# A change to a kernel

A Trainium2 kernel in raw Bass. Each change is traced through the code before it is run; then its result is given, and at the end why.

## The inputs

From the reference program:

~~~python
kernel_name = 'mk_metaformer_d2_conv_nchw256_r4_e4d76e'
~~~

The reference program's inputs, by name, type and shape:

~~~text
x: float32 [8, 64, 24, 24]
L0_conv_w11: float32 [32, 64]
L0_conv_g1: float32 [32]
L0_conv_b1: float32 [32]
L0_conv_m1: float32 [32]
L0_conv_v1: float32 [32]
L0_conv_w12: float32 [64, 496]
L0_conv_g2: float32 [64]
L0_conv_b2: float32 [64]
L0_conv_m2: float32 [64]
L0_conv_v2: float32 [64]
L0_conv_wfc: float32 [64, 128]
L0_conv_bfc: float32 [64]
L0_ffn_Wr: float32 [64, 8]
L0_ffn_br: float32 [8]
L0_ffn_W1: float32 [8, 64, 128]
L0_ffn_b1: float32 [8, 128]
L0_ffn_W2: float32 [8, 128, 64]
L0_ffn_b2: float32 [8, 64]
L0_ffn_gamma: float32 [64]
L0_ffn_beta: float32 [64]
L1_conv_w: float32 [64, 64, 3, 3]
L1_ffn_Wg: float32 [64, 8]
L1_ffn_bg: float32 [8]
L1_ffn_W1: float32 [8, 64, 256]
L1_ffn_b1: float32 [8, 256]
L1_ffn_W2: float32 [8, 256, 64]
L1_ffn_b2: float32 [8, 64]
~~~

## The kernel

This version passes the check below. Parts that the changes do not touch are left out, as marked.

~~~python
from contextlib import ExitStack
import numpy as np
import concourse.bass as bass
from concourse import mybir
BATCH, CH, HT, WD = 8, 64, 24, 24
PIX = HT * WD
MID = 32
EXP = 8
F0 = 128
F1 = 256
HID = F1 // 128
PAIRS = BATCH // 2
COLS = PAIRS * PIX
BANK = 384
TILE = 128
NT = COLS // TILE
NCH = COLS // BANK
CT = BANK // TILE
GROUPS = 2
GCH = NCH // GROUPS
GCOLS = COLS // GROUPS
GTILES = NT // GROUPS
GN = 2 * GTILES
PIECES = 4
PIECE = BANK // PIECES
STATS = 3
STAT = BANK // STATS
HALFPIX = PIX // 2
ROWS = HT // 2
GT = 4
TAPS = 9
PADW = WD + 2
PADN = (HT + 2) * PADW
CAPACITY = -(-BATCH * PIX * 5 // (4 * EXP))
UNITS = EXP * HID
TEAM = 2
TEAMS = EXP // TEAM
BLOCKS = F1 // 64
# ... lines 39 to 41 left out
ALU = mybir.AluOpType
ACT = mybir.ActivationFunctionType
AX = mybir.AxisListType.X
EARLY = {
# ... lines 46 to 53 left out
LATE = {
# ... lines 55 to 57 left out
def places(table):
    out, at = {}, 0
    for name, n in table.items():
        out[name] = (at, at + n)
        at += n
    return out, at
def chunk(c):
    return slice(c * BANK, (c + 1) * BANK)
def tiles(c):
    return range(CT * c, CT * (c + 1))
def chunks_for(p):
    return -(-(p + 1) * PIX // BANK)
def chunks_under(q):
    return -(-(SPANS[q][0] + SPANS[q][1]) // BANK)
def images_for(c):
    return -(-(c + 1) * BANK // PIX)
def images_in(c):
    return c * BANK // PIX
def pieces(c):
    out, a = [], c * BANK
    while a < (c + 1) * BANK:
        p, y0 = a // PIX, a % PIX // WD
        ny = min(HT - y0, ((c + 1) * BANK - a) // WD)
        out.append((p, y0, ny))
        a += ny * WD
    return out
RT_SUM, RT_L1, RT_SOFT1, RT_PICKED, RT_L2, RT_IDX, RT_DIFF, RT_WD, RT_WB, RT_WDT, RT_B2 = 1, 3, 5, 11, 12, 13, 15, 21, 22, 23, 24
GT_LOGITS, GT_APART, GT_ALL = 1, 9, 18
GATE_PIECES = 4
FAR = 3e38
SPANS = [(0, 512), (512, 512), (1024, 512), (1536, 512), (2048, 256)]
STEPS = len(SPANS) * TEAMS * BLOCKS
RING = 2
HELD = 4
BOTH_FROM = 7
GATE_LOADS = [[(0, 2), (2, 4), (4, 8)]] + [[(0, 8)]] * (len(SPANS) - 1)
LN_BANK = [[6, 7, 5, 0, 1, 6], [7, 6, 7, 6, 7, 5]]
BATCHES = [[[0], [1, 2], [3, 4, 5]], [[0, 1, 2], [3, 4], [5]]] + [[[0, 1, 2], [3, 4, 5]]] * 3
ROWS_AT = [0, 3, 6, 6, 6]
SUMS_BANK = [[6, 7, 0], [7, 6, 5]]
AMP_BANK = [2, 3]
Y_BANK = [4, 0]
FC_BANK = [5, 1]
SLOTS = 8
TURNED_BANK = [5, 7]
GROUP_BANK = [0, 6]
CONV_PAIR = [1, 2, 3, 3]
LOGIT_BANK = [5, 6]
TURN_BANK = [6, 7]
def batch_of(i, c):
    return next(b for b, cs in enumerate(BATCHES[i]) if c in cs)
ROOTED = [(0, 0), (0, 1), (0, 2), (1, 0), (1, 1), (1, 2), (2, 1), (3, 0), (3, 1), (4, 0)]
def rooted_by(i, b):
    return len([k for k in range(b + 1) if (i, k) in ROOTED])
def sums_bank(i, b):
    return SUMS_BANK[i][b] if i < 2 else ln_bank(i, BATCHES[i][b][1])
def same_bank(i, c):
    return max([k for k in range(c) if ln_bank(i, k) == ln_bank(i, c)], default=None)
def ln_bank(i, c):
    if (i, c) == (3, 2):
        return GROUP_BANK[1]
    return LN_BANK[i][c] if i < 2 else GROUP_BANK[c // GCH] + (c % GCH + i) % 2
def second_mixture():
    at = [(q, g, b) for q in range(len(SPANS)) for g in range(TEAMS) for b in range(BLOCKS)]
    out = [("hidden", *at[n]) for n in range(2)]
    for n in range(0, STEPS, 2):
        out += [("hidden", *at[k]) for k in range(n + 2, min(n + 4, STEPS))] + [("down", *at[k]) for k in (n, n + 1)]
    return out
ORDER = {
# ... lines 127 to 143 left out
        l1 0, l1 1, products 0 3, amplify 3, products 1 3, fc 0, fc 1, amplify 4, l1 2, l1 3, products 2 3, amplify 5, products 3 3, fc 2, fc 3, moments 1 0,
        moments 1 1, moments 1 2, l1 4, l1 5, root 1 0, products 4 3, products 5 3, fc 4, fc 5, moments 1 3, moments 1 4, moments 1 5, root 1 1, root 1 2,
        router, select 0, hidden0 0, select_scaled 0, hidden0 1, hidden0 2, hidden0 3, select 1, hidden0 4, select_scaled 1, hidden0 5, hidden0 6, hidden0 7,
        hidden0 8, hidden0 9, moments 2 0, moments 2 1, moments 2 2, hidden0 10, hidden0 11, hidden0 12, hidden0 13, hidden0 14, hidden0 15, table 0,
        moments 3 0, square 3 1, square 3 2, copy 3 1, copy 3 2, moments 2 3, root 3 0, moments 2 4, moments 2 5, root 2 1, moments 4 0, square 3 3,
        moments 4 1, square 4 2, copy 4 2, copy 3 3, root 4 0, moments 3 4, moments 3 5, root 3 1, table 1, mix 3, gate 0 2, mix 7, moments 4 3, moments 4 4,
        moments 4 5, mix 10, gate 1 2, mix 60,
    """,
    "DVE": """
        root 0 0, constants, spread 0 0, root 0 1, spread 0 1, spread 0 2, l1 0, root 0 2, shifted 0, shifted 1, shifted 2, shifted 3, spread 0 3, spread 0 4,
        l1 1, shifted 4, shifted 5, spread 0 5, shifted 6, shifted 7, shifted 8, shifted 9, spread_l1 0, l1 2, shifted 10, shifted 11, shifted 12, shifted 13,
        shifted 14, shifted 15, shifted 16, shifted 17, shifted 18, shifted 19, shifted 20, l1 3, shifted 21, shifted 22, shifted 23, spread_l1 1, shifted 24,
        shifted 25, fc 0, fc 1, l1 4, shifted 26, shifted 27, shifted 28, shifted 29, shifted 30, shifted 31, shifted 32, spread_l1 2, spread_l1 3, shifted 33,
        shifted 34, shifted 35, shifted 36, shifted 37, fc 2, shifted 38, shifted 39, shifted 40, l1 5, shifted 41, shifted 42, shifted 43, shifted 44,
        shifted 45, shifted 46, shifted 47, root 1 0, fc 3, spread_l1 4, spread 1 0, spread_l1 5, spread 1 1, spread 1 2, fc 4, fc 5, center_w2, root 1 1, root 1 2,
        spread 1 3, spread 1 4, spread 1 5, router, down0 0 1, down0 1 1, root 2 0, spread 2 0, spread 2 1, spread 2 2, down0 2 1, down0 3 1, root 3 0, spread 3 0, spread 3 1, spread 3 2, root 2 1, conv 0, spread 2 3,
        spread 2 4, conv 1, spread 2 5, root 4 0, spread 4 0, spread 4 1, spread 4 2, root 3 1, gate 0 0, gate 0 1, gate 0 2, gate 0 3, turn_all 0,
        spread 3 3, spread 3 4, spread 3 5, conv 2, mix 1, conv 3, mix 1, root 4 1, mix 1, spread 4 3, spread 4 4, spread 4 5, mix 1, gate 1 0, gate 1 1,
        gate 1 2, gate 1 3, mix 1, turn_all 1, mix 15,
    """,
}
def order(engine):
    mix = iter([step for step in second_mixture()
                if engine == "PE" or (engine == "ACT" and step[0] == "hidden")
                or (engine == "DVE" and step[0] == "down" and step[3] == BLOCKS - 1)])
    out = []
    for entry in ORDER[engine].split(","):
        name, *at = entry.split() or [""]
        at = [int(a) for a in at]
        if name == "mix":
            out += [next(mix) for _ in range(at[0])]
        elif name:
            out.append((name, *at))
    return out
def build(nc, x, early_in, mix0_in, late_in, gates_hbm, out):
# ... lines 179 to 182 left out
    with ctx:
        def sb(name, shape, dt=F32):
            return ctx.enter_context(nc.sbuf_tensor(name, shape, dt))
        def sem(name):
            return ctx.enter_context(nc.semaphore(name))
# ... lines 188 to 190 left out
        def E(name, rows=128):
            return early[0:rows, at_e[name][0]:at_e[name][1]]
        def M(name, rows=128):
            return mix0[0:rows, at_m[name][0]:at_m[name][1]]
        def L(name, rows=128):
            return late[0:rows, at_l[name][0]:at_l[name][1]]
        X = sb("X", [128, COLS])
        D = sb("D", [128, COLS])
        Q = sb("Q", [128, COLS])
        N = sb("N", [128, COLS])
# ... lines 201 to 206 left out
        fill = sb("fill", [128, 128])
        eps = sb("eps", [128, 2])
        bnw = sb("bnw", [128, 8])
        unread = sb("unread", [128, 1])
        amp = sb("amp", [128, NCH, 2, BANK])
        amp_flat = amp[:, :, :, :].rearrange("p c h n -> p (c h n)")
        moved = sb("moved", [128, SLOTS, 2, BANK])
        rl1 = sb("rl1", [32 * PIECES, PIECE])
        rl1sq = sb("rl1sq", [32 * PIECES, 2, PIECE])
        h1 = sb("h1", [128, 4, PIX])
        gram = h1[:, :, 0:BANK]
        yraw = sb("yraw", [128, COLS])
        w1sel = sb("w1sel", [128, PAIRS, 2, F0])
        h0 = amp_flat[:, 0:COLS].rearrange("p (s n) -> p s n", s=4)
        tmp = [D[:, 0:512], D[:, 512:1024]]
        w2sum = sb("w2sum", [128, EXP + 1])
        imsum = sb("imsum", [128, 2, PAIRS])
        msum = sb("msum", [128, 2, BATCH])
        r8 = sb("r8", [8, 16, 8])
# ... lines 226 to 247 left out
        PS = ctx.enter_context(nc.psum_tensor("PS", [128, 8, 512], F32))
        def pair(k, n=BANK, lo=0, hi=128):
            return PS[lo:hi, 2 * k:2 * k + 2, 0:n]
        def psum(bank):
            return PS[:, bank, 0:BANK]
        def cols(t, c):
            return t[:, chunk(c)]
        def icols(t, p, lo=0, hi=128):
            return t[lo:hi, p * PIX:(p + 1) * PIX].rearrange("p (j n) -> p j n", j=2)
        def two(t):
            return t.rearrange("p (j n) -> p j n", j=2)
        x_in = [sem(f"x_in{i}") for i in range(PAIRS)]
        first_ld, rows_ld, early_ld, mix0_ld, late_ld = sem("first_ld"), sem("rows_ld"), sem("early_ld"), sem("mix0_ld"), sem("late_ld")
# ... lines 261 to 264 left out
        root = sem("root")
        rows_zero, sel_zero, sel_done = sem("rows_zero"), sem("sel_zero"), sem("sel_done")
        LN = [{k: sem(f"ln{i}_{k}") for k in
               ("centered", "squared", "copied", "summed", "rooted", "inverted", "spread", "normed")}
              for i in range(5)]
        amp_mm, amp_done = sem("amp_mm"), sem("amp_done")
        moved_in = [sem(f"moved_in{i}") for i in range(SLOTS)]
        moved_sw = [sem(f"moved_sw{i}") for i in range(SLOTS)]
        l1_mm, l1_max, l1_inv, l1_sq, l1_bc = sem("l1_mm"), sem("l1_max"), sem("l1_inv"), sem("l1_sq"), sem("l1_bc")
        turned_mm, gram_done, y_mm, y_copied = sem("turned_mm"), sem("gram_done"), sem("y_mm"), sem("y_copied")
        y_scaled, y_act, fc_mm, x1_done = sem("y_scaled"), sem("y_act"), sem("fc_mm"), sem("x1_done")
        rt, rt_pe, rt_act = sem("rt"), sem("rt_pe"), sem("rt_act")
        w2_less = sem("w2_less")
        sel_w1, sel_w1p, sel_w2, sel_b1 = sem("sel_w1"), sem("sel_w1p"), sem("sel_w2"), sem("sel_b1")
        sel_w2p, sel_b1p = sem("sel_w2p"), sem("sel_b1p")
        f0_mm, f0_act, f0_out, f0_res = sem("f0_mm"), sem("f0_act"), sem("f0_out"), sem("f0_res")
        x2_done = sem("x2_done")
        img0 = sem("img0")
        conv_mm, x3_done = sem("conv_mm"), sem("x3_done")
# ... lines 284 to 290 left out
        def down_bank(m):
            return 6 if m >= BOTH_FROM and m % 2 else 4
        def ring(n):
            return (n + 1) % RING
        def hid(n, half):
            return h2[n // 2 % 2][:, 2 * (n % 2) + half, :]
        def hidden0_pair(n):
            return (0, 1, 3)[n % 3] if n < 8 else (1, 3)[n % 2]
        ov = out.rearrange("(h p) c y z -> h c p (y z)", h=2)
        xv = x.rearrange("(h p) c y z -> p h c (y z)", h=2)
        def landed_by(n):
            return 32 * ((n // GT + 1) // 2)
        def shift_group(queue, landed, c, t, parts):
            n = GT * c + t
            queue.wait_ge(amp_done, 2 * c + 2)
            if n >= SLOTS:
                queue.wait_ge(gram_done, 2 * (n - SLOTS) + 2)
            for s in parts:
                d = shift_of(t, s)
                rows = MID // 2 if d == MID // 2 else MID
                queue.dma_start(moved[MID * s:MID * s + rows, n % SLOTS, :, :], amp[64 * (s // 2) + d:64 * (s // 2) + d + rows, c, :, :]).then_inc(landed[n % SLOTS], 16)
        block = ctx.enter_context(nc.Block())
        @block.sync
        def _(sp):
            sp.dma_start(early[:, 0:at_e["stat_rows"][0]], early_in[:, 0:at_e["stat_rows"][0]]).then_inc(first_ld, 16)
            for p in range(1, PAIRS):
                sp.dma_start(X[0:64, p * PIX:(p + 1) * PIX], xv[p, 0]).then_inc(x_in[p], 16)
                if p == 1:
                    sp.dma_start(early[:, at_e["stat_rows"][0]:at_e["l1_sum"][0]], early_in[:, at_e["stat_rows"][0]:at_e["l1_sum"][0]]).then_inc(rows_ld, 16)
            sp.dma_start(early[:, at_e["l1_sum"][0]:], early_in[:, at_e["l1_sum"][0]:]).then_inc(early_ld, 16)
            sp.dma_start(mix0[:, :], mix0_in).then_inc(mix0_ld, 16)
            for c in range(NCH):
# ... lines 323 to 326 left out
            def gates_to_hbm(g):
                sp.wait_ge(gT_done, 3 * (g + 1))
                dst = gates_hbm[:, GCOLS * g:GCOLS * (g + 1)].rearrange("e (q k n) -> k e q n", q=3, k=3)
                for k in range(3):
                    sp.dma_start(dst[k], gT[32 * k:32 * k + 2 * EXP]).then_inc(gates_out[g], 16)
                sp.wait_ge(gates_out[g], 48)
            def gates_over_channels(q):
                a, n = SPANS[q]
                for k, (e0, e1) in enumerate(GATE_LOADS[q]):
                    for half in range(2):
                        src = gates_hbm[EXP * half + e0:EXP * half + e1, a:a + n].unsqueeze(0).to_broadcast([64, e1 - e0, n])
                        sp.dma_start(gB[q % 2][64 * half:64 * half + 64, e0:e1, 0:n], src).then_inc(gB_in[q][k], 16)
            def store(q):
                a, n = SPANS[q]
                sp.wait_ge(o_add, EXP * (q + 1))
                count = 0
                for p in range(a // PIX, -(-(a + n) // PIX)):
                    lo, hi = max(a, p * PIX), min(a + n, (p + 1) * PIX)
                    for half in range(2):
                        if half == 0 or q < len(SPANS) - 1:
                            sp.dma_start(ov[half][:, p, lo - p * PIX:hi - p * PIX], X[64 * half:64 * half + 64, lo:hi]).then_inc(stored, 16)
                        count += 1
                return count
# ... lines 350 to 362 left out
        def _(pe):
# ... lines 364 to 398 left out
            def unread(n):
                bank, read, count = spare[-1]
                pe.wait_ge(filled, 1)
                pe.wait_ge(read, count)
                for _ in range(n):
                    pe.matmul(PS[:, bank, BANK:BANK + 128], fill[:, :], fill[:, :], start=len(spare) == 1, stop=True, skip_group_check=True)
            def warm(n):
                pe.wait_ge(filled, 1)
                pe.wait_ge(first_ld, 16)
                pe.wait_ge(amp_done, 2 * NCH)
                for _ in range(n):
                    pe.matmul(PS[:, AMP_BANK[1], 0:256], fill[:, :], early[:, 0:256], start=True, stop=True, skip_group_check=True)
            def root_(i, b):
# ... lines 412 to 420 left out
                for k in range(STATS):
                    for j, c in enumerate(cs):
                        a = c * BANK + k * STAT
                        mm = pe.matmul(PS[32 * j:32 * j + 32, bank, BANK:BANK + STAT], mean[:, k], Q[:, a:a + STAT],
                                       start=k == 0, stop=k == STATS - 1, skip_group_check=True)
                mm.then_inc(LN[i]["summed"], 1)
            def spread(i, c):
                b = batch_of(i, c)
                cs = BATCHES[i][b]
                if (i, c) == (0, 0):
                    pe.wait_ge(rows_zero, 1)
                    pe.wait_ge(sel_done, GCH)
                pe.wait_ge(LN[i]["inverted"], b + 1)
                if i != 2:
                    pe.wait_ge(LN[i]["copied"], cs[-1] + 1)
                if (i, c) == (2, GCH):
                    pe.wait_ge(LN[3]["normed"], GCH)
                if i == 3 and c >= GCH:
                    pe.wait_ge(gT_done, 3)
# ... lines 440 to 442 left out
                for k in range(STATS):
                    mm = pe.matmul(PS[:, ln_bank(i, c), k * STAT:(k + 1) * STAT], stat_sel[:, cs.index(c), k],
                                   rows[:, ROWS_AT[i] + b, :], start=True, stop=True, skip_group_check=True)
                mm.then_inc(LN[i]["spread"], 1)
            def amplify(c):
                pe.wait_ge(rows_ld, 16)
                pe.wait_ge(LN[0]["normed"], c + 1)
                if c > 0:
                    pe.wait_ge(amp_done, 2 * c)
                    pe.wait_ge(l1_max, c)
                for half in range(2):
                    q = slice(64 * half, 64 * half + 64)
                    pe.matmul(psum(AMP_BANK[half]), E("w11")[q], N[q, chunk(c)], start=True, stop=True).then_inc(amp_mm, 1)
            def l1(c):
                pe.wait_ge(early_ld, 16)
                pe.wait_ge(amp_done, 2 * c + 2)
                w = E("l1_sum").rearrange("p (k m) -> p k m", k=PIECES)
                for half in range(2):
                    for k in range(PIECES):
                        mm = pe.matmul(PS[32 * k:32 * k + 32, AMP_BANK[0], BANK:BANK + PIECE], w[:, half], amp[:, c, half, k * PIECE:(k + 1) * PIECE],
                                       start=half == 0, stop=half == 1, skip_group_check=True)
                mm.then_inc(l1_mm, 1)
                if c == NCH - 1:
                    spare.append((AMP_BANK[0], l1_max, NCH))
            def turned(t):
                pe.wait_ge(early_ld, 16)
                pe.wait_ge(amp_done, 2)
                pe.wait_ge(LN[0]["normed"], 3)
                w = E("turned").rearrange("p (t m) -> p t m", t=GT)[:, t]
                for half in range(2):
                    if t:
                        pe.wait_ge(gram_done, 2 * (t - 1) + half + 1)
                    pe.matmul(psum(TURNED_BANK[half]), w, amp[:, 0, half, :], start=True, stop=True).then_inc(turned_mm, 1)
            def products(c, t):
                pe.wait_ge(gram_done, 8 * c + 2 * t + 2)
                if t == 0 and c == 1:
                    pe.wait_ge(LN[0]["normed"], 4)
                elif t == 0 and c > 1:
                    pe.wait_ge(y_copied, c - 1)
                w = E("w12").rearrange("p (t o) -> p t o", t=GT)[:, t]
                for half in range(2):
                    mm = pe.matmul(PS[64 * half:64 * half + 64, Y_BANK[c % 2], 0:BANK], w, gram[:, 2 * (t % 2) + half, :],
                                   start=t == 0, stop=t == GT - 1, skip_group_check=True)
                mm.then_inc(y_mm, 1)
                if t == GT - 1 and Y_BANK[c % 2] == spare[-1][0]:
                    spare.append((4, y_copied, c + 1))
            def spread_l1(c):
                pe.wait_ge(l1_sq, c + 1)
                if c == 0:
                    pe.wait_ge(gram_done, 2 * GT)
                if c < 2:
                    pe.wait_ge(LN[0]["normed"], (3, 5)[c])
                else:
                    pe.wait_ge(x1_done, c - 1)
                sel = E("half_rows").rearrange("p (k m) -> p k m", k=PIECES)
                for k in range(PIECES):
                    mm = pe.matmul(PS[:, FC_BANK[c % 2], k * PIECE:(k + 1) * PIECE], sel[:, k], rl1sq[:, c % 2, :], start=True, stop=True,
                                   skip_group_check=True)
                mm.then_inc(l1_bc, 1)
            def fc(c):
                pe.wait_ge(y_act, c + 1)
                pe.matmul(psum(FC_BANK[c % 2]), E("wfcx"), N[:, chunk(c)], start=True, stop=False)
                pe.matmul(psum(FC_BANK[c % 2]), E("wfcy"), yraw[:, chunk(c)], start=False, stop=True).then_inc(fc_mm, 1)
            def route_logits():
                pe.wait_ge(mix0_ld, 16)
                pe.wait_ge(rt, RT_SUM)
                for a in range(2):
                    mm = pe.matmul(PS[0:8, 4, 0:8], msum[:, a, :], M("wr"), start=a == 0, stop=a == 1)
                mm.then_inc(rt_pe, 1)
            def route_loads():
                pe.wait_ge(rt, RT_SOFT1)
                pe.matmul(PS[0:8, 4, 8:16], M("ones8", 8)[:, 0:8], r8[:, 4, :], start=True, stop=True).then_inc(rt_pe, 1)
            def route_picks():
                pe.wait_ge(rt, RT_PICKED)
                pe.matmul(PS[:, 4, 16:32], M("ones8", 8), pickd[:, 0, :, :].rearrange("p b c -> p (b c)"),
                          start=True, stop=True).then_inc(rt_pe, 1)
            def weights():
                pe.wait_ge(rt, RT_WD)
                pe.matmul(PS[:, 5, 32:48], M("ones8", 8), pickd[:, 1, :, :].rearrange("p b c -> p (b c)"),
                          start=True, stop=True)
                pe.matmul(PS[0:8, 5, 0:8], r8[:, 14, :], M("eye8", 8), start=True, stop=True,
                          skip_group_check=True).then_inc(rt_pe, 1)
            def bias():
                pe.wait_ge(rt, RT_WDT)
                pe.wait_ge(w2_less, 4)
                for half in range(2):
                    mm = pe.matmul(PS[64 * half:64 * half + 64, 5, 16:16 + PAIRS], M("b2", 8), wdT[:, PAIRS * half:PAIRS * half + PAIRS],
                                   start=True, stop=True, skip_group_check=True)
                mm.then_inc(rt_pe, 1)
            def hidden0(n):
                p, k = n // 4, n // 2 % 2
# ... lines 534 to 543 left out
                for j in range(2):
                    a = p * PIX + j * HALFPIX
                    for half in range(2):
# ... lines 547 to 549 left out
                        if j == 1:
                            mm.then_inc(f0_mm, 1)
                if n == 0:
                    spare.append((4, rt, RT_IDX))
# ... lines 554 to 594 left out
            def logits(g, k):
                pe.wait_ge(late_ld, 16)
                pe.wait_ge(x3_done, PAIRS // GROUPS * (g + 1))
                pe.wait_ge(LN[4]["normed"], GCH * (g + 1) if g else k + 1)
                for t in tiles(GCH * g + k):
                    n = 2 * (t - GTILES * g)
                    mm = pe.matmul(PS[:, LOGIT_BANK[g], EXP * n:EXP * (n + 2)], N[:, t * TILE:(t + 1) * TILE], L("wg"), start=True, stop=True)
                if k == GCH - 1:
                    mm.then_inc(lg_mm, 1)
            def turn_all(g):
                pe.wait_ge(gt, GT_ALL * (g + 1))
                if g == 0:
                    pe.wait_ge(LN[3]["copied"], NCH)
                else:
                    pe.wait_ge(LN[4]["normed"], NCH)
                for t in range(GTILES):
                    mm = pe.matmul(PS[32 * (t % 3):32 * (t % 3) + 32, TURN_BANK[g], t // 3 * TILE:(t // 3 + 1) * TILE],
                                   gw_flat[:, 2 * EXP * t:2 * EXP * (t + 2)], E("ident"), start=True, stop=True, skip_group_check=True)
                mm.then_inc(gT_mm, 3)
# ... lines 614 to 631 left out
            def down(q, g, b):
# ... lines 633 to 647 left out
                for r in range(TEAM):
                    rows = slice(64 * r, 64 * r + 64)
                    for half in range(2):
                        mm = pe.matmul(PS[64 * half:64 * half + 64, down_bank(m) + r, 0:w], L("w2")[rows, u:u + CH],
                                       hid(n, half)[rows, 0:w], start=b == 0, stop=b == BLOCKS - 1, skip_group_check=True)
                mm.then_inc(f1_out, 1)
            part = {"center": center, "root": root_, "spread": spread, "amplify": amplify, "l1": l1, "turned": turned,
                    "products": products, "spread_l1": spread_l1, "fc": fc, "route_logits": route_logits, "route_loads": route_loads,
# ... lines 656 to 662 left out
        def _(act):
            def load_table(function):
                act.activation(unread[:, :], eps[:, 0:1], function)
            def constants():
                for p in range(PAIRS):
                    act.dma_start(X[64:128, p * PIX:(p + 1) * PIX], xv[p, 1]).then_inc(x_in[p], 16)
                act.wait_ge(epsset, 1)
                load_table(ACT.Sqrt)
                act.wait_ge(first_ld, 16)
                act.activation(bnw[:, 0:1], E("bn1")[:, 3:4], ACT.Sqrt, bias=eps[:, 1:2]).then_inc(bn_a, 1)
                act.activation(bnw[:, 4:5], E("bn2")[:, 3:4], ACT.Sqrt, bias=eps[:, 1:2]).then_inc(bn_a, 1)
            def moments(i, c):
                if i == 2:
                    act.wait_ge(f0_res, images_for(c))
                    act.activation(cols(Q, c), cols(D, c), ACT.Square).then_inc(LN[2]["squared"], 1)
                    return
                square(i, c)
                copy(i, c)
            def square(i, c):
                act.wait_ge(LN[i]["centered"], c + 1)
                act.activation(cols(Q, c), psum(ln_bank(i, c)), ACT.Square).then_inc(LN[i]["squared"], 1)
            def copy(i, c):
                act.wait_ge(LN[i]["centered"], c + 1)
                act.activation(cols(D, c), psum(ln_bank(i, c)), ACT.Copy).then_inc(LN[i]["copied"], 1)
            def root_(i, b):
                n = 32 * len(BATCHES[i][b])
                e = 0 if i in (0, 3) else 1
                act.wait_ge(LN[i]["summed"], b + 1)
                act.activation(roots[0:n, ROWS_AT[i] + b, :], PS[0:n, sums_bank(i, b), BANK:BANK + STAT], ACT.Sqrt,
                               bias=eps[0:n, e:e + 1]).then_inc(LN[i]["rooted"], 1)
                if (i, b) == (1, 2):
                    load_table(ACT.Exp)
            def table(function):
                load_table((ACT.Sqrt, ACT.Gelu)[function])
            def amplify(c):
                act.wait_ge(fold, 2)
                for half in range(2):
                    act.wait_ge(amp_mm, 2 * c + half + 1)
                    act.activation(amp[:, c, half, :], psum(AMP_BANK[half]), ACT.Relu, bias=bnw[:, 3:4],
                                   scale=bnw[:, 2:3]).then_inc(amp_done, 1)
            def l1(c):
                act.wait_ge(l1_inv, c + 1)
                act.activation(rl1sq[:, c % 2, :], rl1sq[:, c % 2, :], ACT.Square).then_inc(l1_sq, 1)
            def products(c, t):
                if t == GT - 1:
                    act.wait_ge(y_mm, GT * (c + 1))
                    act.activation(cols(yraw, c), psum(Y_BANK[c % 2]), ACT.Copy).then_inc(y_copied, 1)
            def fc(c):
                act.wait_ge(y_scaled, c + 1)
                act.activation(cols(yraw, c), cols(yraw, c), ACT.Relu, bias=bnw[:, 7:8], scale=bnw[:, 6:7]).then_inc(y_act, 1)
            def router():
                act.wait_ge(rt, RT_L1)
                act.activation(r8[:, 3, :], r8[:, 0, :], ACT.Exp, bias=r8[:, 1, 0:1], accum_out=r8[:, 2, 0:1]).then_inc(rt_act, 1)
                act.wait_ge(rt, RT_L2)
                act.activation(r8[:, 7, :], r8[:, 6, :], ACT.Exp, accum_out=r8[:, 2, 1:2]).then_inc(rt_act, 1)
                load_table(ACT.Gelu)
                act.wait_ge(rt, RT_DIFF)
                act.activation(r8[:, 12, 1:2], r8[:, 12, 0:1], ACT.Tanh, scale=0.5).then_inc(rt_act, 1)
            def select(p):
                act.wait_ge(rt, RT_IDX)
                act.wait_ge(w2_less, 4)
                w2b1 = M("w2b1").rearrange("p (e n) -> p e n", e=EXP)
                for half in range(2):
                    b = PAIRS * half + p
                    for k in range(2):
                        n = 2 * (2 * p + half) + k
                        e = act.value_load(picki[0:1, 2 * b + k:2 * b + k + 1], min_val=0, max_val=EXP - 1)
                        act.activation(w2b1sel[:, n, :], w2b1[:, bass.ds(e, 1), :], ACT.Copy).then_inc(sel_b1, 1)
            def select_scaled(p):
                for half in range(2):
                    b = PAIRS * half + p
                    for k in range(2):
                        n = 2 * (2 * p + half) + k
                        act.wait_ge(sel_b1, n + 1)
                        act.wait_ge(rt, RT_WB)
                        wk = pickb[:, 2 * b + k:2 * b + k + 1]
                        act.activation(w2sel[:, b, k, :], w2b1sel[:, n, 0:CH], ACT.Copy, scale=wk).then_inc(sel_w2, 1)
            def hidden0(n):
                p, k, half = n // 4, n // 2 % 2, n % 2
                act.wait_ge(f0_mm, n + 1)
                act.wait_ge((sel_b1, sel_b1p)[p // 2], 2 * (2 * (p % 2) + half) + k + 1)
                if n >= 4:
                    act.wait_ge(f0_out, 2 * (p - 1) + k + 1)
                act.activation(two(h0[:, 2 * k + half, :]), pair(hidden0_pair(n), HALFPIX), ACT.Gelu,
                               bias=w2b1sel[:, 2 * (2 * p + half) + k, CH:CH + 1]).then_inc(f0_act, 1)
            def gate(g, k):
                if k == 2:
                    act.wait_ge(gt, GT_ALL * g + GT_APART)
                    act.activation(apart[:, 1, :], apart[:, 0, :], ACT.Tanh, scale=0.5).then_inc(gt_act, 1)
            def hidden(q, g, b):
                n = (TEAMS * q + g) * BLOCKS + b
                w = SPANS[q][1]
                act.wait_ge(late_ld, 16)
                if n < HELD:
                    act.wait_ge(f0_out, 2 * PAIRS)
                else:
                    act.wait_ge(f1_out, n - HELD + 1)
                act.wait_ge(f1_mm, n + 1)
                act.activation(h2[n // 2 % 2][:, 2 * (n % 2):2 * (n % 2) + 2, 0:w], pair(ring(n), w), ACT.Gelu,
                               bias=L("b1")[:, BLOCKS * g + b:BLOCKS * g + b + 1]).then_inc(f1_act, 1)
# ... lines 763 to 773 left out
        def _(pool):
            pool.dma_start(X[0:64, 0:PIX], xv[0, 0]).then_inc(first_x, 16)
            pool.memset(stat_sel[:, :, :, :].bitcast(F32), 0.0).then_inc(sel_zero, 1)
            pool.memset(img[:, :, :].rearrange("p b n -> p (b n)"), 0.0).then_inc(img0, 1)
            pool.wait_ge(sel_zero, 1)
            pool.wait_ge(img0, 1)
            pool.wait_ge(rows_ld, 16)
            for j in range(GCH):
                one = slice(32 * j, 32 * j + 32)
                pool.tensor_copy(stat_sel[one, j], E("stat_rows")[one].rearrange("p (k m) -> p k m", k=STATS)).then_inc(sel_done, 1)
            for c in range(1, NCH):
                for t in range(GT):
                    behind = GT * c + t - 2
                    if behind >= GT:
                        pool.wait_ge(moved_in[behind % SLOTS], landed_by(behind))
                    if (c, t) == (1, GT - 1):
                        pool.wait_ge(still, 1)
                    shift_group(pool, moved_sw, c, t, (2, 3))
            pool.wait_ge(img0, 1)
            pool.wait_ge(mix0_ld, 16)
            pool.wait_ge(rt, RT_IDX)
            for p in range(PAIRS):
                b = PAIRS + p
                w1 = M("w1").rearrange("p (e f) -> p e f", e=EXP)
                for k in range(2):
                    e = pool.value_load(picki[0:1, 2 * b + k:2 * b + k + 1], min_val=0, max_val=EXP - 1)
                    pool.tensor_copy(w1sel[64:128, p, k, :], w1[64:128, bass.ds(e, 1), :]).then_inc(sel_w1p, 1)
            pool.wait_ge(sel_w1p, 2 * PAIRS)
            pool.wait_ge(w2_less, 4)
            w2b1 = M("w2b1").rearrange("p (e n) -> p e n", e=EXP)
            for p in range(PAIRS // 2, PAIRS):
                for half in range(2):
                    b = PAIRS * half + p
                    for k in range(2):
                        n = 2 * (2 * (p - PAIRS // 2) + half) + k
                        e = pool.value_load(picki[0:1, 2 * b + k:2 * b + k + 1], min_val=0, max_val=EXP - 1)
                        pool.tensor_copy(w2b1sel[:, 2 * PAIRS + n, :], w2b1[:, bass.ds(e, 1), :]).then_inc(sel_b1p, 1)
                        pool.wait_ge(sel_b1p, n + 1)
                        pool.wait_ge(rt, RT_WB)
                        wk = pickb[:, 2 * b + k:2 * b + k + 1]
                        pool.tensor_scalar(w2sel[:, b, k, :], w2b1sel[:, 2 * PAIRS + n, 0:CH], wk, None, ALU.mult).then_inc(sel_w2p, 1)
        @block.vector
        def _(ve):
# ... lines 817 to 824 left out
            def then(ins, s=rt):
                ins.then_inc(s, 1)
                step[s.name] = step.get(s.name, 0) + 1
                ve.wait_ge(s, step[s.name])
            def constants():
                ve.wait_ge(first_ld, 16)
                ve.wait_ge(bn_a, 2)
                for k, name in enumerate(("bn1", "bn2")):
# ... lines 833 to 839 left out
                    ve.wait_ge(bn_b, 3 * k + 3)
                    ve.tensor_tensor(bnw[:, o + 3:o + 4], b, bnw[:, o + 1:o + 2], ALU.subtract).then_inc(fold, 1)
            def root_(i, b):
                n = 32 * len(BATCHES[i][b])
# ... lines 844 to 863 left out
            def high_and_low(i, b, n, y):
                then(ve.tensor_scalar(high[0:n], y, E("stat_low")[0:n], None, ALU.mult), root)
                ve.tensor_tensor(rows[0:n, ROWS_AT[i] + b, :], y, high[0:n].bitcast(F32), ALU.subtract).then_inc(LN[i]["inverted"], 1)
            def spread(i, c):
                ve.wait_ge(LN[i]["spread"], c + 1)
                if i == 2:
                    ve.wait_ge(f0_res, images_for(c))
# ... lines 871 to 893 left out
                else:
                    ve.tensor_tensor(cols(N, c), psum(ln_bank(i, c)), cols(D, c), ALU.mult).then_inc(LN[i]["normed"], 1)
            def l1(c):
                ve.wait_ge(l1_mm, c + 1)
                if c > 0:
                    ve.wait_ge(l1_inv, c)
                if c > 1:
                    ve.wait_ge(l1_bc, c - 1)
                ve.tensor_scalar(rl1[:, :], PS[0:32 * PIECES, AMP_BANK[0], BANK:BANK + PIECE], 1e-12, None, ALU.max).then_inc(l1_max, 1)
                ve.wait_ge(l1_max, c + 1)
                q = rl1sq[:, c % 2, :]
                ve.reciprocal(q, rl1[:, :]).then_inc(l1_inv, 1)
            def shifted(n):
                c, t, half = n // 8, n // 2 % 4, n % 2
                k = GT * c + t
                ve.wait_ge(amp_done, 2 * c + 2)
                if c == 0:
                    ve.wait_ge(turned_mm, n + 1)
                    src = psum(TURNED_BANK[half])
                else:
                    ve.wait_ge(moved_in[k % SLOTS], landed_by(k))
                    ve.wait_ge(moved_sw[k % SLOTS], landed_by(k))
                    src = moved[:, k % SLOTS, half, :]
                if n >= 4:
                    ve.wait_ge(y_mm, n // 2 - 1)
                ve.tensor_tensor(gram[:, 2 * (t % 2) + half, :], src, amp[:, c, half, :],
                                 ALU.mult).then_inc(gram_done, 1)
            def spread_l1(c):
                ve.wait_ge(y_copied, c + 1)
                ve.wait_ge(l1_bc, c + 1)
                ve.tensor_tensor(cols(yraw, c), psum(FC_BANK[c % 2]), cols(yraw, c), ALU.mult).then_inc(y_scaled, 1)
            def fc(c):
                ve.wait_ge(fc_mm, c + 1)
                ve.scalar_tensor_tensor(out=cols(X, c), in0=psum(FC_BANK[c % 2]), scalar=E("bfc"), in1=cols(X, c),
                                        op0=ALU.add, op1=ALU.add).then_inc(x1_done, 1)
            def center_w2():
                ve.wait_ge(mix0_ld, 16)
                w2b1 = M("w2b1").rearrange("p (e n) -> p e n", e=EXP)
                ve.tensor_reduce(w2sum[:, 0:EXP], w2b1[:, :, 0:CH], AX, ALU.add).then_inc(w2_less, 1)
                ve.tensor_reduce(w2sum[0:8, EXP:EXP + 1], M("b2", 8), AX, ALU.add).then_inc(w2_less, 1)
                ve.wait_ge(w2_less, 2)
                ve.scalar_tensor_tensor(out=w2b1[:, :, 0:CH], in0=w2sum[:, 0:EXP].unsqueeze(2).to_broadcast([128, EXP, CH]), scalar=-1.0 / CH,
                                        in1=w2b1[:, :, 0:CH], op0=ALU.mult, op1=ALU.add).then_inc(w2_less, 1)
                ve.scalar_tensor_tensor(out=M("b2", 8), in0=w2sum[0:8, EXP:EXP + 1].to_broadcast([8, CH]), scalar=-1.0 / CH,
                                        in1=M("b2", 8), op0=ALU.mult, op1=ALU.add).then_inc(w2_less, 1)
# ... lines 939 to 999 left out
            def pick_w1(b, k):
                w1 = M("w1").rearrange("p (e f) -> p e f", e=EXP)
                ve.wait_ge(mix0_ld, 16)
                e = ve.value_load(picki[0:1, 2 * b + k:2 * b + k + 1], min_val=0, max_val=EXP - 1)
                ve.tensor_copy(w1sel[0:64, b, k, :], w1[0:64, bass.ds(e, 1), :]).then_inc(sel_w1, 1)
            def down0(p, k):
                if k == 1:
                    ve.wait_ge(f0_out, 2 * p + 2)
                    ve.scalar_tensor_tensor(out=icols(D, p), in0=pair(2, HALFPIX), scalar=b2sel[:, p:p + 1],
                                            in1=icols(N, p), op0=ALU.add, op1=ALU.add).then_inc(f0_res, 1)
            def conv(p):
                ve.wait_ge(conv_mm, p + 1)
                for j in range(2):
                    a = p * PIX + j * HALFPIX
                    for lo, hi in ([(0, 128)], [(0, 64), (64, 128)])[j]:
                        o = 64 * j - lo if j else 0
                        last = ve.scalar_tensor_tensor(out=X[lo:hi, a:a + HALFPIX], in0=PS[o:o + hi - lo, 2 * CONV_PAIR[p] + j, 0:HALFPIX],
                                                       scalar=1.0 / TAPS, in1=X[lo:hi, a:a + HALFPIX], op0=ALU.mult, op1=ALU.add)
                last.then_inc(x3_done, 1)
# ... lines 1019 to 1056 left out
            def turn_all(g):
                if g:
                    ve.wait_ge(gates_out[0], 48)
                ve.wait_ge(gT_mm, 3 * (g + 1))
                ve.tensor_copy(gT[:, :, :], PS[0:96, TURN_BANK[g], 0:3 * TILE].rearrange("p (q n) -> p q n", q=3)).then_inc(gT_done, 3)
# ... lines 1062 to 1073 left out
                    e = TEAM * g + r
                    ve.scalar_tensor_tensor(out=tmp[r][:, 0:w], in0=PS[:, down_bank(m) + r, 0:w], scalar=L("b2")[:, e:e + 1],
                                            in1=gB[q % 2][:, e, 0:w], op0=ALU.add, op1=ALU.mult).then_inc(o_mul, 1)
                for r in range(TEAM):
                    ve.wait_ge(o_mul, TEAM * m + r + 1)
                    if r:
                        ve.wait_ge(o_add, TEAM * m + r)
                    ve.tensor_tensor(X[:, a:a + w], tmp[r][:, 0:w], X[:, a:a + w], ALU.add).then_inc(o_add, 1)
            part = {"constants": constants, "root": root_, "spread": spread,
                    "l1": l1, "shifted": shifted, "spread_l1": spread_l1, "fc": fc,
                    "center_w2": center_w2, "router": router, "down0": down0, "conv": conv, "gate": gate, "turn_all": turn_all, "down": down}
            for name, *at in order("DVE"):
                if name in part:
                    part[name](*at)
def halves(a):
    return np.concatenate([a, a], axis=0)
def column(v):
    return np.reshape(v, (-1, 1))
def blockdiag(a):
    out = np.zeros((128, 128), np.float32)
    out[0:64, 0:64] = a
    out[64:128, 64:128] = a
    return out
def pack(table, parts):
    at, n = places(table)
    out = np.zeros((128, n), np.float32)
    for name, (a, b) in at.items():
        part = np.asarray(parts[name])
        part = part.reshape(part.shape[0], -1)
        out[0:part.shape[0], a:b] = part
    return out
def shift_of(t, s):
    return GT * t + s + 1
def gram_weights(w12):
    first, second = np.triu_indices(MID, k=1)
    number = np.zeros((MID, MID), np.int64)
    number[first, second] = np.arange(len(first))
    out = np.zeros((128, GT, CH), np.float32)
    for t in range(GT):
        for s in range(4):
            d = shift_of(t, s)
            for i in range(MID if d < MID // 2 else MID // 2):
                j = (i + d) % MID
                out[MID * s + i, t] = w12[:, number[min(i, j), max(i, j)]]
    return out
def packed(v):
    piece_mean = np.zeros((2, 64, STATS, 2, 16), np.float32)
    stat_rows = np.zeros((4, 2, 16, STATS, 2, 64), np.float32)
    for k in range(STATS):
        for half in range(2):
            piece_mean[half, :, k, :, 2 * k + half] = 1 / CH
            stat_rows[:, :, 2 * k + half, k, half, :] = 1
    l1_sum = np.zeros((128, PIECES, 32), np.float32)
    half_rows = np.zeros((4, 32, PIECES, 2, 64), np.float32)
    for k in range(PIECES):
        l1_sum[:, k, k] = MID / 128
        for half in range(2):
            half_rows[k, half, k, half, :] = 1
    turned = np.zeros((128, GT, 4, MID), np.float32)
    for t in range(GT):
        for s in range(4):
            for i in range(MID):
                turned[shift_of(t, s) + i, t, s, i] = 1
    wg = np.zeros((2, 64, 2, EXP), np.float32)
    wg[0, :, 0] = wg[1, :, 1] = v["L1_ffn_Wg"]
    diag = np.zeros((8, BATCH, 2), np.float32)
    diag[np.arange(8), np.arange(8)] = 1
# ... lines 1141 to 1182 left out
def kernel(**inputs):
    import concourse.bacc as bacc
    from concourse.bass_utils import run_bass_kernel_spmd
    v = {name: np.asarray(a) for name, a in inputs.items()}
    early, mix0, late = packed(v)
    arrays = {"x_in": np.ascontiguousarray(v["x"]), "early_in": early, "mix0_in": mix0, "late_in": late}
    nc = bacc.Bacc("TRN2", target_bir_lowering=False, num_devices=1)
    aps = [nc.dram_tensor(name, a.shape, F32, kind="ExternalInput").ap() for name, a in arrays.items()]
    out = nc.dram_tensor("out", (BATCH, CH, HT, WD), F32, kind="ExternalOutput").ap()
    gates_hbm = nc.dram_tensor("gates_hbm", (2 * EXP, COLS), F32, kind="Internal").ap()
    build(nc, *aps, gates_hbm, out)
    return run_bass_kernel_spmd(nc, [arrays], core_ids=[0]).results[0]["out"]
~~~

## The check

Each version is built for the chip and then run in the instruction-level simulator with its race detector on. The run must end, and the outputs must be finite and agree with the reference within bounds. A version can fail by a data race, a semaphore race, a deadlock, NaN or inf, wrong values, a read of memory that it has not written, or a refusal by the build. The simulator fills memory that was never written with NaN and refuses most reads of bytes that still belong to an earlier tile.

## Change 1, to the kernel above

~~~diff
--- before.py
+++ after.py
@@ -151,11 +151,11 @@
     """,
     "DVE": """
         root 0 0, constants, spread 0 0, root 0 1, spread 0 1, spread 0 2, l1 0, root 0 2, shifted 0, shifted 1, shifted 2, shifted 3, spread 0 3, spread 0 4,
-        l1 1, shifted 4, shifted 5, spread 0 5, shifted 6, shifted 7, shifted 8, shifted 9, spread_l1 0, l1 2, shifted 10, shifted 11, shifted 12, shifted 13,
+        l1 1, shifted 4, shifted 5, spread 0 5, shifted 6, shifted 7, l1_split 0, shifted 8, shifted 9, l1_split 1, spread_l1 0, l1 2, shifted 10, shifted 11, shifted 12, shifted 13,
         shifted 14, shifted 15, shifted 16, shifted 17, shifted 18, shifted 19, shifted 20, l1 3, shifted 21, shifted 22, shifted 23, spread_l1 1, shifted 24,
-        shifted 25, fc 0, fc 1, l1 4, shifted 26, shifted 27, shifted 28, shifted 29, shifted 30, shifted 31, shifted 32, spread_l1 2, spread_l1 3, shifted 33,
-        shifted 34, shifted 35, shifted 36, shifted 37, fc 2, shifted 38, shifted 39, shifted 40, l1 5, shifted 41, shifted 42, shifted 43, shifted 44,
-        shifted 45, shifted 46, shifted 47, root 1 0, fc 3, spread_l1 4, spread 1 0, spread_l1 5, spread 1 1, spread 1 2, fc 4, fc 5, center_w2, root 1 1, root 1 2,
+        shifted 25, fc 0, l1_split 2, fc 1, l1_split 3, l1 4, shifted 26, shifted 27, shifted 28, shifted 29, shifted 30, shifted 31, shifted 32, spread_l1 2, spread_l1 3, shifted 33,
+        shifted 34, shifted 35, shifted 36, shifted 37, fc 2, shifted 38, shifted 39, shifted 40, l1 5, shifted 41, shifted 42, shifted 43, shifted 44, l1_split 4,
+        shifted 45, shifted 46, l1_split 5, shifted 47, root 1 0, fc 3, spread_l1 4, spread 1 0, spread_l1 5, spread 1 1, spread 1 2, fc 4, fc 5, center_w2, root 1 1, root 1 2,
         spread 1 3, spread 1 4, spread 1 5, router, down0 0 1, down0 1 1, root 2 0, spread 2 0, spread 2 1, spread 2 2, down0 2 1, down0 3 1, root 3 0, spread 3 0, spread 3 1, spread 3 2, root 2 1, conv 0, spread 2 3,
         spread 2 4, conv 1, spread 2 5, root 4 0, spread 4 0, spread 4 1, spread 4 2, root 3 1, gate 0 0, gate 0 1, gate 0 2, gate 0 3, turn_all 0,
         spread 3 3, spread 3 4, spread 3 5, conv 2, mix 1, conv 3, mix 1, root 4 1, mix 1, spread 4 3, spread 4 4, spread 4 5, mix 1, gate 1 0, gate 1 1,
@@ -213,6 +213,9 @@
         moved = sb("moved", [128, SLOTS, 2, BANK])
         rl1 = sb("rl1", [32 * PIECES, PIECE])
         rl1sq = sb("rl1sq", [32 * PIECES, 2, PIECE])
+        rl1high = sb("rl1high", [32 * PIECES, PIECE], F32R)
+        rl1rows = sb("rl1rows", [32 * PIECES, 2, PIECE], F32R)
+        half_sel = sb("half_sel", [32 * PIECES, PIECES, 128], F32R)
         h1 = sb("h1", [128, 4, PIX])
         gram = h1[:, :, 0:BANK]
         yraw = sb("yraw", [128, COLS])
@@ -271,6 +274,7 @@
         moved_in = [sem(f"moved_in{i}") for i in range(SLOTS)]
         moved_sw = [sem(f"moved_sw{i}") for i in range(SLOTS)]
         l1_mm, l1_max, l1_inv, l1_sq, l1_bc = sem("l1_mm"), sem("l1_max"), sem("l1_inv"), sem("l1_sq"), sem("l1_bc")
+        l1_high, l1_rows, half_done = sem("l1_high"), sem("l1_rows"), sem("half_done")
         turned_mm, gram_done, y_mm, y_copied = sem("turned_mm"), sem("gram_done"), sem("y_mm"), sem("y_copied")
         y_scaled, y_act, fc_mm, x1_done = sem("y_scaled"), sem("y_act"), sem("fc_mm"), sem("x1_done")
         rt, rt_pe, rt_act = sem("rt"), sem("rt_pe"), sem("rt_act")
@@ -487,16 +491,16 @@
                 if t == GT - 1 and Y_BANK[c % 2] == spare[-1][0]:
                     spare.append((4, y_copied, c + 1))
             def spread_l1(c):
-                pe.wait_ge(l1_sq, c + 1)
+                pe.wait_ge(l1_rows, c + 1)
                 if c == 0:
+                    pe.wait_ge(half_done, 1)
                     pe.wait_ge(gram_done, 2 * GT)
                 if c < 2:
                     pe.wait_ge(LN[0]["normed"], (3, 5)[c])
                 else:
                     pe.wait_ge(x1_done, c - 1)
-                sel = E("half_rows").rearrange("p (k m) -> p k m", k=PIECES)
                 for k in range(PIECES):
-                    mm = pe.matmul(PS[:, FC_BANK[c % 2], k * PIECE:(k + 1) * PIECE], sel[:, k], rl1sq[:, c % 2, :], start=True, stop=True,
+                    mm = pe.matmul(PS[:, FC_BANK[c % 2], k * PIECE:(k + 1) * PIECE], half_sel[:, k], rl1rows[:, c % 2, :], start=True, stop=True,
                                    skip_group_check=True)
                 mm.then_inc(l1_bc, 1)
             def fc(c):
@@ -703,6 +707,10 @@
             def l1(c):
                 act.wait_ge(l1_inv, c + 1)
                 act.activation(rl1sq[:, c % 2, :], rl1sq[:, c % 2, :], ACT.Square).then_inc(l1_sq, 1)
+                act.wait_ge(l1_sq, c + 1)
+                if c > 0:
+                    act.wait_ge(l1_rows, c)
+                act.activation(rl1high[:, :], rl1sq[:, c % 2, :], ACT.Copy, scale=E("stat_low")).then_inc(l1_high, 1)
             def products(c, t):
                 if t == GT - 1:
                     act.wait_ge(y_mm, GT * (c + 1))
@@ -781,6 +789,9 @@
             for j in range(GCH):
                 one = slice(32 * j, 32 * j + 32)
                 pool.tensor_copy(stat_sel[one, j], E("stat_rows")[one].rearrange("p (k m) -> p k m", k=STATS)).then_inc(sel_done, 1)
+            pool.wait_ge(sel_done, GCH)
+            pool.wait_ge(early_ld, 16)
+            pool.tensor_copy(half_sel[:, :, :], E("half_rows").rearrange("p (k m) -> p k m", k=PIECES)).then_inc(half_done, 1)
             for c in range(1, NCH):
                 for t in range(GT):
                     behind = GT * c + t - 2
@@ -903,6 +914,11 @@
                 ve.wait_ge(l1_max, c + 1)
                 q = rl1sq[:, c % 2, :]
                 ve.reciprocal(q, rl1[:, :]).then_inc(l1_inv, 1)
+            def l1_split(c):
+                ve.wait_ge(l1_high, c + 1)
+                if c > 1:
+                    ve.wait_ge(l1_bc, c - 1)
+                ve.tensor_tensor(rl1rows[:, c % 2, :], rl1sq[:, c % 2, :], rl1high[:, :].bitcast(F32), ALU.subtract).then_inc(l1_rows, 1)
             def shifted(n):
                 c, t, half = n // 8, n // 2 % 4, n % 2
                 k = GT * c + t
@@ -1080,7 +1096,7 @@
                         ve.wait_ge(o_add, TEAM * m + r)
                     ve.tensor_tensor(X[:, a:a + w], tmp[r][:, 0:w], X[:, a:a + w], ALU.add).then_inc(o_add, 1)
             part = {"constants": constants, "root": root_, "spread": spread,
-                    "l1": l1, "shifted": shifted, "spread_l1": spread_l1, "fc": fc,
+                    "l1": l1, "l1_split": l1_split, "shifted": shifted, "spread_l1": spread_l1, "fc": fc,
                     "center_w2": center_w2, "router": router, "down0": down0, "conv": conv, "gate": gate, "turn_all": turn_all, "down": down}
             for name, *at in order("DVE"):
                 if name in part:
@@ -1126,9 +1142,9 @@
     l1_sum = np.zeros((128, PIECES, 32), np.float32)
     half_rows = np.zeros((4, 32, PIECES, 2, 64), np.float32)
     for k in range(PIECES):
-        l1_sum[:, k, k] = MID / 128
+        l1_sum[:, k, k] = l1_sum[:, k, 16 + k] = MID / 128
         for half in range(2):
-            half_rows[k, half, k, half, :] = 1
+            half_rows[k, half, k, half, :] = half_rows[k, 16 + half, k, half, :] = 1
     turned = np.zeros((128, GT, 4, MID), np.float32)
     for t in range(GT):
         for s in range(4):
~~~

### Trace

1. The diff, in order.
- DVE ORDER: `l1_split 0..5` is inserted at six places; nothing else moves.
- New SBUF: `rl1high` [128, 96] F32R, `rl1rows` [128, 2, 96] F32R, `half_sel` [128, 4, 128] F32R.
- New semaphores: `l1_high`, `l1_rows`, `half_done`.
- PE `spread_l1`: waits `l1_rows` in place of `l1_sq`, adds `half_done`, and takes operands `half_sel` and `rl1rows`. The banks stay FC_BANK 5 and 1.
- ACT `l1`: a second activation writes `rl1high`.
- Pool: one copy into `half_sel`, before the shift DMAs.
- DVE `l1_split`: writes `rl1rows`. It is entered in `part`.
- Host: `l1_sum` gains column 16+k, and `half_rows` gains row 16+half.

2. Which values reach the rows? `w[:, half]` now has columns half and 16+half equal to MID/128. In piece k, partitions 32k and 32k+16 hold half 0, and 32k+1 and 32k+17 hold half 1. The accumulation over half (`start=half == 0`) still sums both. The other rows are 0, become 1e-12 by the max, 1e12 by the reciprocal and 1e24 by the square. All are finite in fp32, and `half_rows` weighs them with 0.

3. Does the split add up? `rl1high = F32R(y * stat_low)`, then `rl1rows = F32R(y - rl1high)`. Where stat_low is 0 the row holds rounded y; where it is 1 the row holds the remainder. `half_rows` adds row half and row 16+half, so the sum is high plus low. This is the scheme of `high_and_low`, whose partner `stat_rows` has the same (4, 2, 16) partition split. The values of `stat_low` are set in unprinted lines of `packed`; the layout of `stat_rows` spans four groups of 32, which fits 128 rows.

4. Operand legality. The matmul now takes F32R on both sides, as the stat `spread` does with `stat_sel` and `rows`. Both operands are written as F32R, by Pool and DVE. An ACT Copy with a [128,1] scale operand is among the forms the Trainium skill gives in ScalarE: Activation LUTs. DVE reads three SBUF tensors, all starting at partition 0, so no quadrant mismatch arises. The output is 96 fp32 columns at offsets 0, 96, 192 and 288 in one bank.

5. Who writes `half_sel` and `stat_low` before the first read? Pool waits `early_ld` 16 and already waited `rows_ld` 16, then copies all 4*128 columns. PE waits `half_done` 1 at c = 0 and later calls follow on the same queue. ACT reads `E("stat_low")` after `l1_inv`, which DVE raises behind `l1_mm`; PE's `l1` waited `early_ld`, and DVE itself used `stat_low` in its earlier `root 0 0`. The load is therefore ordered through DVE and PE.

6. Is `rl1sq` overwritten too early? DVE `l1(c)` for c > 1 waits `l1_bc` c-1. For c = 2 that is 1: `spread_l1 0` finished, which waited `l1_rows` 1, after `l1_split 0` read slot 0, after `l1_high` 1 closed ACT's read. For c = 5, `l1_bc` 4 covers `l1_split 3`. The removed `l1_sq` wait on PE is replaced through `l1_rows`, `l1_high` and ACT's own `act.wait_ge(l1_sq, c + 1)`.

7. Is `rl1high` (one slot) safe? ACT waits `l1_rows` c before writing for c > 0, so the previous split has read it. Is `rl1rows` slot c%2 safe? `l1_split` waits `l1_bc` c-1, so PE has read slot contents of c-2. At c = 0 and 1 the slots are fresh. Each semaphore has a single incrementing engine and waits rise by one per trip.

8. Could the new cycle ACT `l1 1` → `l1_rows` 1 → DVE `l1_split 0` block? Before `l1_split 0`, DVE runs `l1 1` and `shifted 0..7`. `shifted 7` needs `y_mm` 2 and `turned_mm` 8, both from PE, where no wait is tied to `l1_rows` 1 before `gram_done` 8. ACT enters `l1 0` with nothing new ahead of it, so `l1_high` 1 comes. `l1_split 1`, after `shifted 9`, needs ACT `l1 1`, hence `l1_inv` 2 and `l1_rows` 1, both earlier on DVE. `shifted 8, 9` need `y_mm` 3 (`products 0 2`) and the moved chunk; Pool's extra wait is only on `early_ld`. PE's `spread_l1 1` must follow `products 0 2`; the PE list is left out.

9. Middle trip. `l1_split 2`, after `fc 0`, needs ACT `l1 2`, which stands after ACT `fc 0, fc 1, amplify 4`. `fc 1` needs `y_scaled` 2 (DVE `spread_l1 1`, earlier). `amplify 4` needs `l1_max` 4 (DVE `l1 3`, earlier). Could PE hold `amplify 4` behind something that waits `fc 1`? `x1_done` 2 gates `spread_l1 3`, which already needed `l1_sq` 4, after ACT's `amplify 4`; that order was impossible before. `l1_split 3`, after `fc 1`, needs ACT `l1 3` with `l1_inv` 4 and `l1_rows` 3: both are earlier. `l1 4` wants `l1_bc` 3 from `spread_l1 2`, with `l1_rows` 3 given.

10. Last trip. `l1_split 4`, after `shifted 44`, needs ACT `l1 4`, which stands after `fc 2, fc 3, moments 1 0..1 2`. `fc 3` needs `y_scaled` 4 (DVE `spread_l1 3`, earlier). `moments 1 2` needs `centered` 3 from PE's `center`, which reads X chunk 2, written by DVE `fc 2` after `shifted 37`. Formerly the first DVE step to need `moments 1 2` was `root 1 0`, after `shifted 47`. If PE issued that center behind `products 5 2`, which waits `gram_done` 46, DVE would stop at 45 and a hang would follow. `products 5 1` waits 44, which is met. The PE list and `center` are left out, so this is open. `l1_split 5`, after `shifted 46`, needs ACT `l1 5`, with `l1_inv` 6 and `l1_rows` 5, both earlier; ACT has nothing between.

11. Does the Pool copy disturb anything? It waits on `sel_done`, then on a load that depends on no compute. The DMAs behind it are only delayed; their semaphore values are unchanged.

12. Space: 384 + 768 + 2048 = 3200 bytes per partition. The whole cannot be formed because many allocations are left out.

13. Weighing. No race, wrong operand or bad value follows from the printed lines. The riskiest new access is the single-slot `rl1high`, closed by `act.wait_ge(l1_rows, c)`; the riskiest wait is `l1_split 4` against the unprinted PE order. Eight DVE steps lie between `fc 2` and that point, room for the center to be issued. The forecast is a pass, with deadlock as the main alternative.

Verdict before the run: it passes the check (chance of passing: 77 in 100).

### Result

The version passed the check. It also gave the right result on a Trainium2 chip.

## Why change 1 passed

A near version failed with a data race:

~~~text
RaceCondition: Serialization hazard (Pool instruction with Q7 core 0 reading SBUF partitions 32-47 then Pool instruction with Q7 core 2 reading SBUF partitions 32-47): the earlier instruction is Pool instruction #9 and engine Pool is only synchronized with Pool instructions through #7 when the current instruction issues; two Q7 cores both reading, or both writing, the same 16 SBUF partitions at the same time can corrupt data and hang the Pool engine (seen on trn2 hardware). Make the Pool engine wait for the earlier instruction's completion before it issues the current one.
Earlier instruction:
[cut]
~~~

From that version to this one (the hunks that bear on the fault; one other is left out):

~~~diff
--- before.py
+++ after.py
@@ -790,4 +790,5 @@
                 one = slice(32 * j, 32 * j + 32)
                 pool.tensor_copy(stat_sel[one, j], E("stat_rows")[one].rearrange("p (k m) -> p k m", k=STATS)).then_inc(sel_done, 1)
+            pool.wait_ge(sel_done, GCH)
             pool.wait_ge(early_ld, 16)
             pool.tensor_copy(half_sel[:, :, :], E("half_rows").rearrange("p (k m) -> p k m", k=PIECES)).then_inc(half_done, 1)
~~~

The place that could most easily break is Pool. `one = slice(32 * j, 32 * j + 32)` makes the j = 1 copy start at partition 32, so Q7 core 0 reads 32-47 there. The new `half_sel` copy starts at partition 0 and spans 128, so core 2 reads 32-47. Program order on Pool does not order two cores. `pool.wait_ge(sel_done, GCH)` does: GCH is 3, and each of the three copies raises `sel_done` by 1, so all have completed before the new copy issues.

The near version lacked that line. Its message names "Q7 core 0 reading SBUF partitions 32-47 then Pool instruction with Q7 core 2 reading SBUF partitions 32-47", which fits the j = 1 copy, the only Pool copy before it that starts at partition 32, and the `half_sel` copy; by the same count the j = 2 copy clashes too (core 0 against core 4 on 64-79). `early_ld` alone proves a DMA landed, not that Pool's copies ended. The different columns read do not help: the rule is per 16 partitions.

That both-reading rule comes from the message. The Trainium skill's GPSIMD Engine Reference states that consecutive Pool instructions are no barrier between cores, with a stale read as its example. The one hunk left out of the diff is marked there as not bearing on the fault.

The trace in hindsight. The forecast was right, but the trace never raised the Pool core overlap. Step 11 mentions the `sel_done` wait but not the hazard that it removes, and step 13 names `rl1high` as the riskiest access instead.

Step 8, "Pool's extra wait is only on `early_ld`", is false: there are two, `sel_done` 3 and `early_ld` 16. Step 4, "DVE reads three SBUF tensors", is false: `l1_split` reads two, `rl1sq` and `rl1high`, and writes the third.

Steps 6, 7 and 9 recount correctly. Step 10's numbers (46 for `products 5 2`, 45 at the stop) hold; its open doubt rested on the left-out PE order and `center`, and the pass settles that no hang occurs. Steps 3 and 5 leaned on left-out `stat_low` lines; the pass bears them out.

To carry over. When a Pool compute instruction is added beside others with a different start partition, count the Q7 cores from each operand's start and require a completion wait wherever two cores meet on the same 16 partitions, even if both only read.
